# A change to a kernel

A Trainium2 kernel in raw Bass for eight cores. Each change is traced through the code before it is run; then its result is given, and at the end why.

## The inputs

From the reference program:

~~~python
kernel_name = 'mk_hybrid_d1_jaxref_1024_317c5b'
~~~

The reference program's inputs, by name, type and shape, before any split over the cores:

~~~text
L0_attn_a_x: float32 [8, 2048, 1024]
L0_attn_a_q_proj_weight: float32 [1024, 1024]
L0_attn_a_k_proj_weight: float32 [1024, 1024]
L0_attn_a_v_proj_weight: float32 [1024, 1024]
L0_attn_a_o_proj_weight: float32 [1024, 1024]
L0_attn_b_Wq: float32 [1024, 1024]
L0_attn_b_Wv: float32 [1024, 1024]
L0_attn_b_Wg: float32 [1024, 1024]
L0_attn_b_Wo: float32 [1024, 1024]
L0_attn_b_beta: float32 [16]
L0_attn_b_ln_gamma: float32 [1024]
L0_attn_b_ln_beta: float32 [1024]
L0_ffn_gw1: float32 [256, 1024]
L0_ffn_gb1: float32 [256]
L0_ffn_gw2: float32 [8, 256]
L0_ffn_gb2: float32 [8]
L0_ffn_qWm: float32 [1024, 1024]
L0_ffn_qU: float32 [8, 1024, 16]
L0_ffn_qS: float32 [8, 16]
L0_ffn_qV: float32 [8, 16, 1024]
L0_ffn_qb: float32 [1024]
L0_ffn_kWm: float32 [1024, 1024]
L0_ffn_kU: float32 [8, 1024, 16]
L0_ffn_kS: float32 [8, 16]
L0_ffn_kV: float32 [8, 16, 1024]
L0_ffn_kb: float32 [1024]
L0_ffn_vWm: float32 [1024, 1024]
L0_ffn_vU: float32 [8, 1024, 16]
L0_ffn_vS: float32 [8, 16]
L0_ffn_vV: float32 [8, 16, 1024]
L0_ffn_vb: float32 [1024]
L0_ffn_oWm: float32 [1024, 1024]
L0_ffn_oU: float32 [8, 1024, 16]
L0_ffn_oS: float32 [8, 16]
L0_ffn_oV: float32 [8, 16, 1024]
L0_ffn_ob: float32 [1024]
~~~

## The kernel

This version passes the check below. Parts that the changes do not touch are left out, as marked.

~~~python
import numpy as np
import ml_dtypes
import concourse.bass as bass
import concourse.mybir as mybir
from concourse.bass_utils import run_bass_kernel_spmd
F32 = mybir.dt.float32
BF16 = mybir.dt.bfloat16
AF = mybir.ActivationFunctionType
ALU = mybir.AluOpType
AX = mybir.AxisListType
D = 1024
T = 2048
ND = 8
NT = 16
NP = 8
DH = 64
CH = 512
# ... lines 18 to 20 left out
FFN = ("f1", "f2")
# ... lines 22 to 24 left out
    if L not in FFN:
        return t + 3
    return t + 3 if t <= 7 else t + 6
class Grp:
    def __init__(self, kind, L, args, n, w, by="v", source=None):
        self.kind, self.L, self.args = kind, L, args
        self.n, self.w, self.by, self.source = n, w, by, source
        self.done_k = None
        self.f = self.rel = self.bank = None
        self.before = None
# ... lines 35 to 37 left out
        self.tiles = []
        self.pv = self.dn = None
class Att:
    def __init__(self, L, h, p, n):
        self.L, self.h, self.p = L, h, p
        self.n = n
        self.gi = None
class Plan:
    def __init__(self):
        self.steps = []
        self.at = {}
# ... lines 49 to 52 left out
        self.banks = [7]
        self.turn = 0
# ... lines 55 to 58 left out
    def step(self, *a):
        self.steps.append(a)
    def count(self, name, key=None, n=1):
# ... lines 62 to 87 left out
    def advance(self):
        self.tick += 1
        self.flush(upto=self.tick)
    def begin(self, grp):
        bank = self.banks[self.turn % len(self.banks)]
        self.turn += 1
        grp.bank = bank
        grp.before = self.bank_user.get(bank)
        self.bank_user[bank] = grp
        self.nf += 1
        grp.f = self.nf
        self.at[("f", grp.kind, grp.L) + grp.args] = grp.f
    def atoms(self, grp, i0, i1):
        if i0 == 0:
            if grp.kind == "T":
                self.flush(key=("ln", grp.L, grp.args[0]))
            self.begin(grp)
            if grp.kind == "O" and grp.args[1] == 0:
                self.ob(grp.L, grp.args[0] + 1)
        self.step("F", grp, i0, i1)
        if i1 == grp.n:
            if grp.by == "v":
                self.nv += 1
                grp.rel = self.nv
                self.at[("v", grp.kind, grp.L) + grp.args] = grp.rel
            else:
                self.na += 1
                grp.rel = self.na
                self.at[("a", grp.kind, grp.L) + grp.args] = grp.rel
            self.step("fe", grp)
            self.after(grp)
    def after(self, grp):
        L, k, a = grp.L, grp.kind, grp.args
# ... lines 121 to 129 left out
        elif k == "O" and a[1] == 1:
            t = a[0]
            self.step("xs", L, t)
            if L != "f2":
# ... lines 134 to 144 stand in the diff
        if self.raws[L]:
            self.step("rl", L, self.raws[L].pop(0), "evicted", rel)
    def xl(self, L, t):
        self.step("xl", L, t)
    def ob(self, L, t):
        if L in FFN and t < NT:
# ... lines 151 to 161 left out
    def dense(self, items):
        for it in items:
            if isinstance(it, Grp):
                self.atoms(it, 0, it.n)
                self.advance()
            else:
                self.do(it)
# ... lines 169 to 172 left out
def build_plan():
    P = Plan()
    def o_items(L, tiles, by="v"):
        out = []
        for i, t in enumerate(tiles):
# ... lines 178 to 180 left out
            if L != "f2" and i > 1:
                out.append(Grp("T", L, (tiles[i - 2],), ND, 0.35, by))
            out.append(Grp("O", L, (t, 1), ND, 1.0))
        if L != "f2":
            out += [Grp("T", L, (x,), ND, 0.35, by) for x in tiles[-2:]]
# ... lines 186 to 192 stand in the diff
        out = []
        ek, eq = [], []
        if L in FFN:
            if k_ch and p + 1 < NP:
                ek = [Grp("EK", L, (p + 1, i), 4, 0.35) for i in range(2)]
            nh, np_ = (h, p + 1) if p + 1 < NP else (h + 1, 0)
            if nh < 2:
                eq = [Grp("EQ", L, (nh, np_, i), 4, 0.35) for i in range(2)]
        elif (h, p) != (1, NP - 1):
            nx = (h, p + 1) if p + 1 < NP else (1, 0)
            out += [("wl", L, "K") + nx, ("wl", L, "Q") + nx]
        ks = [Grp("K", L, (p, ch), ND, 1.0) for ch in k_ch]
        qs = [Grp("Q", L, (h, p, cl), ND, 1.0) for cl in range(2)]
        nk = [Grp("NK", L, (p, ch // 2), 2, 1.0, source=ks[2 * i + 1]) for i, ch in enumerate(k_ch[::2])]
        nq = Grp("NQ", L, (h, p), 2, 1.0, source=qs[1])
        for g in nk + [nq]:
            P.at[("nid", g.kind, L) + g.args] = len(P.norms)
            P.norms.append(g)
        if len(ks) == 4:
            out += ks[:3] + [nk[0], ks[3]] + ek[:1] + [qs[0]] + ek[1:] + [nk[1], qs[1], nq] + eq
        elif len(ks) == 2:
            out += ks + [qs[0], nk[0], qs[1], nq]
        else:
            out += qs + [nq] + eq
        return out
# ... lines 218 to 229 left out
    P.do = do
    def needs(g):
        k, L, a = g.kind, g.L, g.args
# ... lines 233 to 254 left out
    def attention(L, h, jobs):
        P.banks, P.turn = [7], 0
# ... lines 257 to 283 left out
        for items, by in jobs:
# ... lines 285 to 296 left out
        def ready(e, k):
            it, early = e[0], e[2]
# ... lines 299 to 303 left out
        def run(e, k, a1):
            nonlocal cur, ai, done_w, credit
            it = e[0]
# ... lines 307 to 330 left out
        def fill(k):
# ... lines 332 to 342 left out
            it = e[0]
# ... lines 344 to 351 left out
        def close(c):
            P.nd += 1
            for x in pend:
                x.dn = P.nd
            P.step("D", list(pend))
# ... lines 357 to 364 stand in the diff
            P.step("ge", c.g, c)
            P.count("cx", ("cx", L, h, c.g.p))
            for i in range(18):
# ... lines 368 to 396 left out
        P.flush(key="gn")
        overdue(len(cyc))
        for st in rest:
# ... lines 400 to 409 left out
    P.banks, P.turn = [7, 0, 1, 2, 3], 0
# ... lines 411 to 419 left out
    P.do = do_x
    kq = {(g.kind,) + g.args: g for g in kq_items("a", 0, 0, (0, 1)) if isinstance(g, Grp)}
    items = [("norm", 0), ("norm", 1)]
# ... lines 423 to 432 left out
    P.flush(upto=P.tick + 5)
# ... lines 434 to 442 left out
    for p in range(2, NP):
# ... lines 444 to 447 left out
        jobs.append((x, p))
    jobs.append((late[NT - 1] + kq_items("a", 1, 0, (2, 3)), NP))
    attention("a", 0, jobs)
    P.flush(upto=P.tick + 5)
# ... lines 452 to 459 stand in the diff
            P.atoms(g, ND - 1, ND)
            P.advance()
        P.dense(its[4:])
        P.flush(upto=P.tick + 5)
# ... lines 464 to 472 stand in the diff
        P.raws[L] = seq
        if L == "f2":
            f_pre(L)
        P.step("f_load", L, P.ncy, P.nd)
        P.count("lr", ("lr", L))
        P.count("gl", ("gl", L))
        if L == "f1":
# ... lines 480 to 506 stand in the diff
        for p in range(1, NP):
            jobs.append((kq_items(L, 0, p, (0, 1, 2, 3)), p))
        jobs.append((kq_items(L, 1, 0, ()), NP))
        attention(L, 0, jobs)
        P.flush(upto=P.tick + 5)
        second_half(L, ())
        P.flush(upto=P.tick + 5)
    def b_layer():
# ... lines 515 to 517 left out
        P.banks, P.turn = [7, 0, 1, 2, 3, 4, 5, 6], 0
# ... lines 519 to 521 left out
        for c in range(4):
            o, late = {}, []
            if c >= 1:
                its = o_items("b", list(range(4 * c - 4, 4 * c - c // 3)))
# ... lines 526 to 530 left out
            for d in range(ND):
                P.dense([Grp("bv", "b", (c, d), ND, 1.0), Grp("bq", "b", (c, d), ND, 1.0), ("ysq", c, d)])
                if c >= 1 and d < 2:
                    bap(c - 1, 6 + d)
                P.dense(o.get(d, []))
# ... lines 536 to 543 stand in the diff
                P.count("bz", ("bz", c, d))
                if d % 2:
                    P.count("bzg", ("bzg", c, d))
# ... lines 547 to 549 left out
                    bap(c, d - 2)
                if d % 2 and late:
                    P.dense([late.pop(0)])
# ... lines 553 to 559 stand in the diff
    tail("f2")
    return P
def _mk_consts():
# ... lines 563 to 577 left out
class Eng:
# ... lines 579 to 581 left out
    def wait_ge(self, sem, v):
        if v and v > self.seen.get(sem.name, 0):
            self.seen[sem.name] = v
            self.e.wait_ge(sem, v)
def build_program():
    nc = bass.Bass("TRN2", target_bir_lowering=False)
    P = build_plan()
    at = P.at
    dr = {}
    def din(name, shape, dtype=F32):
        dr[name] = nc.dram_tensor(name, shape, dtype, kind="ExternalInput")
    din("xin", [T, D])
    for w in ("aWv", "aWo", "fWv", "fWo", "bWo"):
        din(w, [D, D])
# ... lines 596 to 602 stand in the diff
    din("fbk", [128, 8])
    din("fbv", [128, D])
    din("fbo", [128, D])
    din("gw1", [128, ND * 256])
# ... lines 607 to 616 left out
    dr["y"] = nc.dram_tensor("y", [T, D], F32, kind="ExternalOutput")
    dr["Xs"] = nc.dram_tensor("Xs", [T, D], F32, kind="Internal")
# ... lines 619 to 622 left out
    KT = sb("KT", [128, 16384], BF16)
    VT = sb("VT", [128, 16384], BF16)
    W1 = sb("W1", [128, 8192], BF16)
# ... lines 626 to 649 left out
    def misc(n):
        a = MISC[:, mo[0]:mo[0] + n]
        mo[0] += n
        return a
    RING = [misc(1024) for _ in range(NRING)]
    QT = [misc(1024) for _ in range(2)]
    KS = misc(1024)
    QS = misc(1024)
    RAWB = [misc(2048) for _ in range(2)]
# ... lines 659 to 673 stand in the diff
    YQ = [MISC[:, 8192 + d * 512:8192 + (d + 1) * 512] for d in range(ND)]
    ST = [MISC[:, 12288 + i * 1024:12288 + (i + 1) * 1024].bitcast(F32) for i in range(2)]
    BM = [MISC[:, 14336 + i * 1024:14336 + (i + 1) * 1024].bitcast(F32) for i in range(4)]
    Z1 = [MISC[:, 18432 + i * 1024:18432 + (i + 1) * 1024].bitcast(F32) for i in range(2)] + PVF
# ... lines 678 to 680 left out
    PSD = [nc.alloc_psum_tensor(f"psd{i}", [128, 1024], F32) for i in range(2)]
    PSX = [nc.alloc_psum_tensor(f"psx{i}", [128, 512], F32) for i in range(4)]
    BK = [PSD[0][:, 0:512], PSD[0][:, 512:1024], PSD[1][:, 0:512], PSD[1][:, 512:1024],
# ... lines 684 to 689 left out
    def xt(L, dt, t0, n):
        return xcol(ARENA[L][0], dt, t0, n)
# ... lines 692 to 709 left out
    sem = nc.alloc_semaphore
    sSC, sPV, sDN, sFL = sem("t_score"), sem("t_pv"), sem("t_den"), sem("t_grp")
    aEX, aGE, aYQ, aGT, aBS = (sem("s_exp"), sem("s_grp"),
                                         sem("s_ysq"), sem("s_gate"), sem("s_bst"))
    vFE, vGE, vCX, vLN, vXN, vPR, vGT, vBS, vBA, vSF = (
        sem("v_grp"), sem("v_pvout"), sem("v_ctx"), sem("v_stat"), sem("v_xn"), sem("v_pool"),
        sem("v_gate"), sem("v_bst"), sem("v_bap"), sem("v_self"))
# ... lines 717 to 728 stand in the diff
    gNG, gRS, gSF = sem("g_guard"), sem("g_rstd"), sem("g_self")
    aLM = sem("s_lam")
    aSF = sem("s_self")
# ... lines 732 to 737 left out
    for st in P.steps:
        if st[0] == "xl":
            s_ = slot(st[1], st[2])
            n["xl"][s_] += 16
            dv[("xl", st[1], st[2])] = n["xl"][s_]
        elif st[0] == "xs":
            s_ = slot(st[1], st[2])
            n["xs"][s_] += 16
# ... lines 746 to 767 stand in the diff
        if s_ < 2:
            return RAW[s_]
# ... lines 770 to 776 stand in the diff
        return ARE[ARENA[L][1]][:, 8192 + 3 * 2048:16384].bitcast(F32)
    NGV, NGA = 16, 3
    def gate_v(L, n_):
        return (at[("gate", L)] - 1) * NGV + n_
    with nc.Block("main") as blk:
        @blk.tensor
        def _(t_):
            t = Eng(t_)
            mm = t_.matmul
            gates = [0]
            def operands(g):
                L, a, k = g.L, g.args, g.kind
                if g.before is not None:
                    if g.before.by == "v":
# ... lines 791 to 797 stand in the diff
                    for tt in range(hi + 1):
                        if ("v", "T", prev, tt) in at:
                            t.wait_ge(vFE, at[("v", "T", prev, tt)])
                        else:
                            t.wait_ge(aGE, at[("a", "T", prev, tt)])
                if k in ("NK", "NQ", "bs"):
                    t.wait_ge(dCO, NCO)
                if k == "V":
# ... lines 806 to 812 stand in the diff
                        key = ("v", e, L, a[0], 1) if k == "K" else ("v", e, L, a[0], a[1], 1)
                        t.wait_ge(vFE, at[key])
                    else:
                        h = (a[1] // 2) if k == "K" else a[0]
                        p = a[0] if k == "K" else a[1]
                        n_ = at[("wl", L, k, h, p)]
                        t.wait_ge(dWL[k][(n_ - 1) % 2], 16 * ((n_ - 1) // 2 + 1))
                elif k == "NK":
# ... lines 821 to 829 stand in the diff
                elif k == "O":
                    if L == "b":
                        t.wait_ge(dWL["O"], 32)
                    else:
                        t.wait_ge(vCX, at[("cx", L, a[0] // 8, NP - 2)])
                        if L == "a":
                            t.wait_ge(dWL["O"], 16)
                        else:
                            t.wait_ge(vFE, at[("v", "EO", L, 7, 1)])
# ... lines 839 to 841 left out
                elif k == "bs":
                    if a[1] == 0:
                        t.wait_ge(vFE, at[("v", "bq", "b", a[0], 7)])
                    else:
                        t.wait_ge(aYQ, 8 * a[0] + 8)
            def atom(g, i):
                L, a, k, o = g.L, g.args, g.kind, BK[g.bank]
# ... lines 849 to 856 stand in the diff
                    return mm(o, w[:, i * 128:(i + 1) * 128], xt(L, i, ch * CH, CH), start=st, stop=sp)
                if k == "Q":
                    h, p, cl = a
                    w = QS if L in FFN else QS2[(at[("wl", L, "Q", h, p)] - 1) % 2]
                    return mm(o, w[:, i * 128:(i + 1) * 128],
                              xt(L, i, h * 1024 + cl * CH, CH), start=st, stop=sp)
# ... lines 863 to 872 stand in the diff
                    p = a[0] if k == "EK" else a[1]
                    b = 4 * a[-1] + i
                    return mm(o[:, i * 128:(i + 1) * 128], LVT[x][:, b * 128:(b + 1) * 128],
# ... lines 876 to 888 left out
                if k == "bs":
                    c, w = a
                    src = YB[c % 2][i] if w == 0 else YQ[i]
                    return mm(o, ONES[:], src, start=st, stop=sp)
            for st in P.steps:
                if st[0] == "F":
# ... lines 895 to 897 left out
                    for i in range(st[2], st[3]):
                        if g.kind in ("bv", "bq", "bg") and g.args[0] == 0 and i == 0:
                            if g.kind == "bg":
                                t.wait_ge(dBG, 16 * ND)
                            else:
# ... lines 903 to 908 stand in the diff
                    if st[3] == g.n:
                        ins.then_inc(sFL, 1)
                elif st[0] == "att_on":
                    t.wait_ge(vFE, st[1])
                    t.wait_ge(aGE, st[2])
                elif st[0] == "att_off":
                    t.wait_ge(aEX, st[1])
                    t.wait_ge(vFE, st[2])
                elif st[0] == "b_begin":
                    t.wait_ge(vCX, at[("cx", "f1", 1, NP - 1)])
                elif st[0] == "S":
# ... lines 920 to 922 left out
                    t.wait_ge(vFE, at[("v", "Q", L, h, p, 1)])
                    t.wait_ge(vFE, at[("v", "K", L, p, c.tk // 4)])
# ... lines 925 to 934 left out
                elif st[0] == "PV":
                    c = st[1]
                    g = c.g
                    if c.tk == 0:
                        t.wait_ge(vFE, max(at[("v", "V", g.L, m, j)]
                                           for m in range(g.n) for j in range(2)))
                    va = VT[:, c.tk * 1024 + g.p * 128:c.tk * 1024 + (g.p + 1) * 128]
                    for (cl, s, msk, ti) in c.tiles:
                        if c.tk == 0 and g.gi > 1:
                            t.wait_ge(vGE, 3 * (g.gi - 1) - 2 + cl)
# ... lines 945 to 953 left out
                    ins.then_inc(sPV, 1)
                elif st[0] == "D":
                    if st[1][0].tk == 0 and st[1][0].g.gi > 1:
                        t.wait_ge(vGE, 3 * (st[1][0].g.gi - 1))
                    for c in st[1]:
                        g = c.g
                        for (cl, s, _, ti) in c.tiles:
                            r = RING[(ti - 1) % NRING]
                            lastk = c.tk == g.n - 1 - (4 if (g.L == "a" and cl == 0) else 0)
                            for hd in range(2):
                                q0 = 64 * cl + 32 * hd
                                ins = mm(DENB[q0:q0 + 32, s:CH], ONES[:, 0:32],
# ... lines 966 to 978 stand in the diff
                    for dt in range(ND):
                        o = BK[4][:, 16 + dt:17 + dt]
                        mm(o, ACC[src][:, dt * 128:(dt + 1) * 128], ONESF[:], start=True, stop=False)
                        mm(o, xn(src, NT - 2)[:, dt * 128:(dt + 1) * 128], ONES[:, 0:1],
                           start=False, stop=False)
# ... lines 984 to 995 stand in the diff
                                 GW2[:, i * 8:(i + 1) * 8], start=(i == 0), stop=(i == 1))
                    ins.then_inc(sGA, 1)
                    gates[0] += 1
        @blk.scalar
        def _(s_):
# ... lines 1001 to 1003 left out
            s_.dma_start(IDENTB[:], dr["IDENTB"][:]).then_inc(dID, 16)
            for dst, name in consts:
                s_.dma_start(dst, dr[name][:]).then_inc(dCO, 16)
            s.wait_ge(dCO, NCO)
            for st in P.steps:
                if st[0] == "E":
# ... lines 1010 to 1014 left out
                    for (cl, q0, _, ti) in c.tiles:
                        s.wait_ge(sSC, ti)
                        if ti > NRING:
                            o = at[("tile", ti - NRING)]
                            s.wait_ge(sPV, o.pv)
# ... lines 1020 to 1024 left out
                elif st[0] == "fe" and st[1].by == "a":
                    g = st[1]
                    L, a = g.L, g.args
                    s.wait_ge(sFL, g.f)
                    if g.kind == "T":
                        nx = NEXT[L]
                        src = BK[g.bank].bitcast(BF16).rearrange("p (a n) -> p a n", a=ND)
                        o = (a[0] // 8) * 8192 + (a[0] % 8) * 128
# ... lines 1033 to 1038 stand in the diff
                            s.wait_ge(vBA, at[("ba", c - 2, d)])
                        s_.activation(GT[c % 2][d], BK[g.bank], AF.Silu).then_inc(aGE, 1)
                elif st[0] == "b_begin":
                    s_.activation(LAM[:], BETA, AF.Sigmoid).then_inc(aLM, 1)
                elif st[0] == "ysq":
                    _, c, d = st
                    s.wait_ge(vFE, at[("v", "bq", "b", c, d)])
                    if c >= 1:
                        s.wait_ge(sFL, at[("f", "bs", "b", c - 1, 1)])
                    s_.activation(YQ[d], YB[c % 2][d], AF.Square).then_inc(aYQ, 1)
                elif st[0] == "bz":
                    _, c, d = st
# ... lines 1051 to 1056 left out
                elif st[0] == "bst":
                    c = st[1]
                    s.wait_ge(vBS, 2 * c + 1)
                    s_.activation(BM[1], BM[1], AF.Ln, bias=EPSC).then_inc(aSF, 1)
                    nself[0] += 1
                    s.wait_ge(aSF, nself[0])
                    s_.activation(BM[2], BM[1], AF.Exp, scale=-0.5).then_inc(aBS, 1)
                elif st[0] == "gate":
# ... lines 1065 to 1069 left out
                    s.wait_ge(vGT, gates[0] * NGV + 4)
                    s_.activation(SM[:, 32:40], SM[:, 16:24], AF.Exp, bias=SM[:, 31:32]).then_inc(aGT, 1)
                    gates[0] += 1
        @blk.vector
        def _(v_):
# ... lines 1075 to 1086 left out
            for st in P.steps:
                if st[0] == "att_on":
                    v.wait_ge(dCO, NCO)
                if st[0] == "fe" and st[1].by == "v":
                    g = st[1]
                    L, a, k, o = g.L, g.args, g.kind, BK[g.bank]
                    v.wait_ge(sFL, g.f)
# ... lines 1094 to 1121 left out
                            join()
                            ins = v_.tensor_tensor(KMX[:, p:p + 1], KMX[:, p:p + 1], KMX[:, 13:14],
                                                   ALU.max)
                    elif k == "NQ":
# ... lines 1126 to 1134 stand in the diff
                    elif k in ("EK", "EQ"):
                        i = a[-1]
                        h, p = (0, a[0]) if k == "EK" else (a[0], a[1])
                        key = (L, (k[1], h, p))
                        v.wait_ge(dRW[rawslot[key]], rawval[key])
# ... lines 1140 to 1149 left out
                    elif k == "T":
                        nx = NEXT[L]
                        src = o.bitcast(BF16).rearrange("p (a n) -> p a n", a=ND)
# ... lines 1153 to 1165 left out
                    elif k == "bq":
                        c, d = a
                        v.wait_ge(vFE, at[("v", "bv", "b", c, d)])
                        if c >= 2:
                            v.wait_ge(sFL, at[("f", "bs", "b", c - 2, 0)])
# ... lines 1171 to 1208 left out
                elif st[0] == "ln1":
                    _, L, tt = st
# ... lines 1211 to 1220 left out
                elif st[0] == "ln2":
                    _, L, tt = st
# ... lines 1223 to 1230 left out
                elif st[0] == "bz" and st[2] % 2 == 0:
                    _, c, d = st
                    n_ = at[("bz", c, d)]
# ... lines 1234 to 1248 left out
                elif st[0] == "bap":
                    _, c, d = st
# ... lines 1251 to 1260 left out
                elif st[0] == "gate":
# ... lines 1262 to 1264 left out
                    def gi_(ins):
                        nv_[0] += 1
                        ins.then_inc(vGT, 1)
                    def gj():
                        v.wait_ge(vGT, nv_[0])
# ... lines 1270 to 1292 left out
                    for i, x in ((2, "v"), (1, "k"), (0, "q")):
                        key = (L, "U" + x)
                        v.wait_ge(dRW[rawslot[key]], rawval[key])
                        gi_(v_.tensor_scalar(LU[x], raw(key), SM[:, 60 + i:61 + i], None, ALU.mult))
                    gates[0] += 1
                elif st[0] == "o_load" and st[1] in FFN:
# ... lines 1299 to 1305 stand in the diff
            g = Eng(g_)
            n_self = 2
            g_.memset(PWR[:, 0:1], -0.5).then_inc(gSF, 1)
            g_.memset(PWR[:, 1:2], 0.5).then_inc(gSF, 1)
            g.wait_ge(gSF, n_self)
            for st in P.steps:
                if st[0] == "rs":
                    _, L, tt = st
# ... lines 1314 to 1320 left out
                elif st[0] == "pr":
                    _, L, tt = st
# ... lines 1323 to 1329 left out
                elif st[0] == "bz" and st[2] % 2:
                    _, c, d = st
                    n_ = at[("bz", c, d)]
                    g.wait_ge(vBS, 2 * c + 2)
                    if n_ > 4:
                        g.wait_ge(vBA, n_ - 4)
                    z = Z1[d % 4]
                    n_self += 1
                    g_.tensor_mul(z, YB[c % 2][d], BM[2]).then_inc(gSF, 1)
                    g.wait_ge(gSF, n_self)
                    g_.tensor_sub(z, z, BM[3]).then_inc(gZ, 1)
                elif st[0] == "neg":
                    _, L, h, q, grp = st
# ... lines 1343 to 1354 left out
                if st[0] == "wl":
                    _, L, x, h, p = st[1]
# ... lines 1357 to 1368 left out
                    else:
                        n_ = at[st[1]]
                        if n_ > 2:
                            h2, p2 = divmod(n_ - 3, NP)
                            if x == "K":
                                g.wait_ge(sFL, at[("f", "K", "a", p2, 2 * h2 + 1)])
                            else:
                                g.wait_ge(sFL, at[("f", "Q", "a", h2, p2, 1)])
                        dst = (KS2 if x == "K" else QS2)[(n_ - 1) % 2]
                        g_.dma_start(dst, dr["aWk" if x == "K" else "aWq"][p]
                                     ).then_inc(dWL[x][(n_ - 1) % 2], 16)
                elif st[0] == "sq":
                    _, L, x = st[:3]
                    if x == "K":
                        p, ch = st[3:]
                        nid, i = at[("nid", "NK", L, p, ch // 2)], ch % 2
                        src = KT[:, p * 2048 + ch * CH:p * 2048 + (ch + 1) * CH]
                        g.wait_ge(vFE, at[("v", "K", L, p, ch)])
                    else:
                        h, p, cl = st[3:]
                        nid, i = at[("nid", "NQ", L, h, p)], cl
                        src = QT[at[("att", L, h, p)] % 2][:, cl * CH:(cl + 1) * CH]
                        g.wait_ge(vFE, at[("v", "Q", L, h, p, cl)])
                    if nid >= 2:
                        g.wait_ge(sFL, P.norms[nid - 2].f)
                    o = (nid % 2) * 1024 + i * CH
                    g_.tensor_mul(SQ[:, o:o + CH], src, src).then_inc(gSQ, 1)
# ... lines 1396 to 1403 left out
                elif st[0] == "ob":
                    _, L, tt = st
                    g.wait_ge(dCO, NCO)
                    g.wait_ge(dXL[slot(L, tt)], dv[("xl", L, tt)])
                    g_.tensor_add(xo(L, tt), xo(L, tt), OB).then_inc(gOB, 1)
                elif st[0] == "f_load":
                    L = st[1]
# ... lines 1411 to 1426 stand in the diff
                    x = "bv" if q < 4 else "bq"
                    for d in range(2 * (q % 4), 2 * (q % 4) + 2):
                        g_.dma_start(BW[x][:, d * 1024:(d + 1) * 1024],
                                     dr["bW" + x[1]][d]).then_inc(dBW[d], 16)
                elif st[0] == "b_load":
                    g.wait_ge(sPV, st[1])
# ... lines 1433 to 1437 left out
        def _(p_):
            p = Eng(p_)
            for st in P.steps:
                if st[0] == "xl":
                    _, L, tt = st
# ... lines 1443 to 1445 left out
                    else:
                        if L == "b":
                            p.wait_ge(sFL, at[("f", "bg", "b", 1, 7)] if tt >= 8 else at[("f", "bv", "b", 0, 0)])
                        else:
                            p.wait_ge(sFL, at[("base", L)])
# ... lines 1451 to 1455 left out
                        if slot(L, tt) >= 3:
                            p.wait_ge(sFL, at[("f", "Q", L, 1, NP - 1, 1)])
                        if L == "b" and tt < 3:
                            for t0 in (11, 12, 13):
                                p.wait_ge(dXS[slot("f1", t0)], dv[("xs", "f1", t0)])
                                p.wait_ge(vXN, at[("ln2", "f1", t0)])
# ... lines 1462 to 1466 left out
                elif st[0] == "xs":
                    _, L, tt = st
                    p.wait_ge(vFE, at[("v", "O", L, tt, 1)])
                    p_.dma_start(dr[DST[L]][tt * 128:(tt + 1) * 128, :], xo(L, tt)
                                 ).then_inc(dXS[slot(L, tt)], 16)
                elif st[0] == "f_load":
                    L = st[1]
                    p.wait_ge(sPV, st[2])
                    p.wait_ge(sDN, st[3])
                    if L == "f2":
                        p.wait_ge(sFL, at[("f", "bq", "b", 3, 7)])
                    p_.dma_start(GW1, dr["gw1"][:]).then_inc(dGL, 16)
                elif st[0] == "vb":
                    _, L, done = st
                    p.wait_ge(sFL, at[done])
                    p_.dma_start(vbias(L), dr["fbv"][:]).then_inc(dGL, 16)
                elif st[0] == "rl":
# ... lines 1484 to 1491 stand in the diff
                            p.wait_ge(vFE, at[("v", "bq", "b", 3, 7)])
                    else:
# ... lines 1494 to 1501 stand in the diff
                        src = dr["fW" + key[0].lower()][key[2]]
                    s_ = rawslot[(L, key)]
                    p_.dma_start(rawplace(L, s_), src).then_inc(dRW[s_], 16)
# ... lines 1505 to 1507 left out
def host_inputs(inp):
    c = np.ascontiguousarray
    def a(name):
        return np.asarray(inp[name], dtype=np.float32)
# ... lines 1512 to 1520 left out
    d["fWk"] = slices(a("L0_ffn_kWm"))
    d["fWq"] = slices(a("L0_ffn_qWm"))
    d["bWo"] = c(a("L0_attn_b_Wo").T)
# ... lines 1524 to 1531 stand in the diff
    d["fbv"] = c(np.tile(a("L0_ffn_vb").reshape(1, D), (128, 1)))
    d["fbo"] = c(np.tile(a("L0_ffn_ob").reshape(1, D), (128, 1)))
    d["gw1"] = c(a("L0_ffn_gw1").T.reshape(8, 128, 256).transpose(1, 0, 2).reshape(128, 2048))
# ... lines 1535 to 1553 left out
~~~

## The check

Each version is built for the chip and then run in the instruction-level simulator with its race detector on. The run must end, and the outputs must be finite and agree with the reference within bounds. A version can fail by a data race, a semaphore race, a deadlock, NaN or inf, wrong values, a read of memory that it has not written, or a refusal by the build. The simulator fills memory that was never written with NaN and refuses most reads of bytes that still belong to an earlier tile.

## Change 1, to the kernel above

~~~diff
--- before.py
+++ after.py
@@ -134,11 +134,8 @@
                 self.norm(L, t)
             else:
                 self.load_next(L, t)
-        elif k == "EV" and a[1] == 1:
-            if a[0] >= 6:
-                self.raw_next(L, grp.rel)
-            elif a[0] >= 1:
-                self.step("rl", L, ("O", a[0] - 1), "evicted", grp.rel)
+        elif k == "EO" and a[1] == 1 and a[0] < 2:
+            self.step("rl", L, ("O", a[0] + 6), "evicted", grp.rel)
         elif k in ("EK", "EQ") and a[-1] == 1:
             self.raw_next(L, grp.rel)
     def raw_next(self, L, rel):
@@ -186,7 +183,7 @@
         return out
     def f_pre(L):
         done = ("f", "Q", "a", 1, NP - 1, 1) if L == "f1" else ("f", "bg", "b", 3, 7)
-        for key in ("Uv", "Uk", "Uq", ("V", 6), ("V", 7)):
+        for key in ("Uv", "Uk", "Uq", ("K", 0, 0), ("Q", 0, 0)):
             P.step("rl", L, key, "projected", done)
         P.step("vb", L, done)
     def kq_items(L, h, p, k_ch):
@@ -357,8 +354,8 @@
             pend.clear()
             if not c.last:
                 return
-            if h == 1 and L == "a" and c.g.p < 6:
-                P.step("rl", "f1", ("V", c.g.p), "scored", c.pv)
+            if h == 1 and L == "a" and c.g.p < 4:
+                P.step("vw", "f1", c.g.p, c.pv)
             if h == 1 and L == "f1":
                 P.step("bw", c.g.p, c.pv)
             P.flush(key="gn")
@@ -452,8 +449,11 @@
     do(("wl", "a", "O", 0, 0))
     second_half("a", (2, 3))
     P.flush(upto=P.tick + 5)
-    def o_dense(L, tiles):
+    def o_dense(L, tiles, xv=None):
         its = o_items(L, tiles, "a")
+        if xv:
+            x = [Grp("XV", xv, (c,), ND, 1.0, "a") for c in range(3)]
+            its = its[:-2] + [x[0], its[-2], x[1], x[2], its[-1]]
         for g in its[:4]:
             P.atoms(g, 0, ND - 1)
         for g in its[:4]:
@@ -464,9 +464,9 @@
     def tail(L):
         P.banks, P.turn = [7, 0, 1, 2, 3], 0
         P.step("att_off", P.nt, P.nv)
-        o_dense(L, list(range(8, NT)))
+        o_dense(L, list(range(8, NT)), "f1" if L == "a" else None)
     def ffn(L):
-        seq = [x for p in range(NP) for x in (("K", 0, p), ("Q", 0, p))] + [("Q", 1, 0), ("Q", 1, 1)]
+        seq = [x for p in range(1, NP) for x in (("K", 0, p), ("Q", 0, p))] + [("Q", 1, 0), ("Q", 1, 1)]
         for p in range(1, NP):
             if p + 1 < NP:
                 seq.append(("Q", 1, p + 1))
@@ -480,27 +480,36 @@
             tail("a")
         else:
             b_tail()
+        P.banks, P.turn = [7, 0, 1, 2, 3], 0
         P.count("gate", ("gate", L))
-        P.step("gate", L, P.nv, P.na, P.ng)
-        P.step("rl", L, "Uo", "gate", 13)
-        P.step("rl", L, ("O", 5), "gate", 14)
-        P.step("rl", L, ("O", 6), "gate", 15)
-        P.dense([Grp("EV", L, (blk, j), 1, 1.0) for blk in range(ND) for j in range(2)])
+        vs = [Grp("V", L, (m, j), ND + 1, 1.0) for m in range(NT) for j in range(2)]
+        P.step("gt", L, 1, P.nv, P.na, P.ng)
+        P.dense([Grp("XV", L, (3,), ND, 1.0, "a")])
+        P.step("gate", L)
+        P.step("gt", L, 2)
+        for g in vs[:2]:
+            P.atoms(g, 0, ND)
+        P.step("gt", L, 3)
+        for g in vs[2:5]:
+            P.atoms(g, 0, ND)
+        for key, n in ((("O", 0), 1), (("O", 1), 2), (("O", 2), 2), ("Uo", 13), (("O", 3), 14), (("O", 4), 15)):
+            P.step("rl", L, key, "gate", n)
+        for g in vs[:5]:
+            P.atoms(g, ND, ND + 1)
+            P.advance()
+        P.dense([Grp("EK", L, (0, i), 4, 0.35) for i in range(2)])
+        P.dense([Grp("EQ", L, (0, 0, i), 4, 0.35) for i in range(2)])
+        P.dense(vs[5:10])
         P.count("ol", ("ol", L))
         P.step("o_load", L)
-        P.step("rl", L, ("O", 7), "gate", 16)
+        P.step("rl", L, ("O", 5), "gate", 16)
         items = []
-        items += [Grp("EK", L, (0, i), 4, 0.35) for i in range(2)]
-        items += [Grp("EQ", L, (0, 0, i), 4, 0.35) for i in range(2)]
-        for m in range(NT):
-            items += [Grp("V", L, (m, j), ND, 1.0) for j in range(2)]
         eo = [[Grp("EO", L, (blk, j), 1, 1.0) for j in range(2)] for blk in range(ND)]
-        for it in kq_items(L, 0, 0, (0, 1, 2, 3)):
-            items.append(it)
-            if it.kind in ("K", "Q") and eo:
+        for i, g in enumerate(vs[10:]):
+            items.append(g)
+            if i >= 6 and i % 2 == 0:
                 items += eo.pop(0)
-        for x in eo:
-            items += x
+        items += kq_items(L, 0, 0, (0, 1, 2, 3))
         P.dense(items)
         P.flush(upto=P.tick + 5)
         jobs = []
@@ -536,8 +545,8 @@
             if c == 0:
                 P.step("o_load", "b")
             if c == 3:
-                for blk in range(6):
-                    P.step("rl", "f2", ("V", blk), "projected", ("f", "bq", "b", 3, 7))
+                for q in range(4):
+                    P.step("vw", "f2", q, None)
             P.dense([Grp("bs", "b", (c, 0), ND, 1.0), Grp("bs", "b", (c, 1), ND, 1.0)])
             P.step("bst", c)
             for d in range(ND):
@@ -553,7 +562,7 @@
         bap(3, 6)
         bap(3, 7)
     def b_tail():
-        o_dense("b", list(range(11, NT)))
+        o_dense("b", list(range(11, NT)), "f2")
     ffn("f1")
     b_layer()
     ffn("f2")
@@ -596,7 +605,7 @@
     for w in ("aWk", "aWq", "fWk", "fWq", "bWq", "bWv", "bWg"):
         din(w, [NP, 128, D])
     for x in "qkvo":
-        din(f"fVT{x}", [128, D])
+        din(f"fV{x}", [128, D])
         din(f"fU{x}", [128, D])
     din("fS", [128, 4])
     din("fbq", [128, 8])
@@ -659,15 +668,19 @@
     RAW = [a.bitcast(F32) for a in RAWB]
     LVT = {x: misc(1024) for x in "kqv"}
     LU = {x: misc(1024) for x in "kqv"}
-    LVT["o"], LU["o"] = LVT["v"], LU["v"]
+    LVT["o"] = LVT["v"]
     SQ = misc(2048)
     DN = misc(1024).bitcast(F32)
-    PVF = [misc(1024).bitcast(F32) for _ in range(2)]
+    PVB16 = [misc(1024) for _ in range(2)]
+    PVF = [a.bitcast(F32) for a in PVB16]
+    LU["o"] = PVB16[0]
     RB = [misc(1024).bitcast(F32) for _ in range(2)]
     OB = misc(2048).bitcast(F32)
     KS2 = [KS, RAWB[0][:, 0:1024]]
     QS2 = [QS, RAWB[1][:, 0:1024]]
     GW1 = KT[:, 12288:16384].bitcast(F32)
+    VW = KT[:, 0:8192]
+    PX = KT[:, 8192:10240]
     ACC = {"a": MISC[:, 17408:19456].bitcast(F32), "b": MISC[:, 20480:22528].bitcast(F32)}
     YB = [[MISC[:, i * 4096 + d * 512:i * 4096 + (d + 1) * 512] for d in range(ND)]
           for i in range(2)]
@@ -717,12 +730,13 @@
     gMK, gSQ, gOB = sem("g_mask"), sem("g_sq"), sem("g_ob")
     dXL = [sem(f"d_xl{i}") for i in range(6)]
     dXS = [sem(f"d_xs{i}") for i in range(6)]
-    dRW = [sem(f"d_raw{i}") for i in range(11)]
+    dRW = [sem(f"d_raw{i}") for i in range(8)]
     dWL = {"V": [sem("d_wv0"), sem("d_wv1")], "O": sem("d_wo"), "K": [sem("d_wk0"), sem("d_wk1")],
            "Q": [sem("d_wq0"), sem("d_wq1")]}
     dCO, dLR, dOL, dGL = sem("d_const"), sem("d_lr"), sem("d_ol"), sem("d_gl")
     dID = sem("d_ident")
     dBG = sem("d_bg")
+    dVW = sem("d_vw")
     dBW = [sem(f"d_bw{d}") for d in range(ND)]
     sGA = sem("t_gate")
     gPR, gZ, aZ, vZ = sem("g_pool"), sem("g_z"), sem("s_z"), sem("v_z")
@@ -746,22 +760,20 @@
             dv[("xs", st[1], st[2])] = n["xs"][s_]
     xs_end = n["xs"]
     rawslot, rawval = {}, {}
-    cntr = [0] * 11
-    places = {"Uv": 2, "Uk": 3, "Uq": 4, "Uo": 2, ("V", 6): 0, ("V", 7): 1}
-    places.update({("V", b): 5 + b for b in range(6)})
-    places.update({("O", b): 6 + b for b in range(5)})
-    places.update({("O", 5): 3, ("O", 6): 4, ("O", 7): 2})
+    cntr = [0] * 8
+    places = {"Uv": 2, "Uk": 3, "Uq": 4, "Uo": 2}
+    places.update({("O", b): s_ for b, s_ in enumerate((5, 6, 7, 3, 4, 2, 5, 6))})
     turn = 0
     for st in P.steps:
         if st[0] == "rl":
             key = (st[1], st[2])
+            if st[2] == ("K", 0, 0):
+                turn = 0
             if st[2] in places:
                 s_ = places[st[2]]
             else:
                 s_ = turn % 2
                 turn += 1
-            if st[2] == ("V", 6):
-                turn = 0
             cntr[s_] += 16
             rawslot[key], rawval[key] = s_, cntr[s_]
     def rawplace(L, s_):
@@ -770,7 +782,7 @@
         if s_ < 5:
             o = 8192 + (s_ - 2) * 2048
             return ARE[ARENA[L][1]][:, o:o + 2048].bitcast(F32)
-        return KT[:, (s_ - 5) * 2048:(s_ - 4) * 2048].bitcast(F32)
+        return KT[:, s_ * 2048:(s_ + 1) * 2048].bitcast(F32)
     def raw(key):
         return rawplace(key[0], rawslot[key])
     def vbias(L):
@@ -791,7 +803,7 @@
                         t.wait_ge(vFE, g.before.rel)
                     else:
                         t.wait_ge(aGE, g.before.rel)
-                if k in ("V", "K", "Q", "bv", "bq", "bg"):
+                if k in ("V", "XV", "K", "Q", "bv", "bq", "bg"):
                     prev = {"a": "x", "f1": "a", "b": "f1", "f2": "b"}[L]
                     hi = {"V": lambda: a[0], "K": lambda: 4 * a[1] + 3,
                           "Q": lambda: 8 * a[0] + 4 * a[2] + 3}.get(k, lambda: 4 * a[0] + 3)()
@@ -806,7 +818,9 @@
                     if L == "a":
                         t.wait_ge(dWL["V"][a[1]], 16)
                     else:
-                        t.wait_ge(vFE, at[("v", "EV", L, 7, 1)])
+                        t.wait_ge(dVW, 64 * at[("gate", L)])
+                elif k == "XV":
+                    t.wait_ge(dLR, 48 * at[("lr", L)])
                 elif k in ("K", "Q"):
                     if L in FFN:
                         e = "E" + k
@@ -821,9 +835,9 @@
                     t.wait_ge(gSQ, at[("sqk", L, a[0], 2 * a[1] + 1)])
                 elif k == "NQ":
                     t.wait_ge(gSQ, at[("sqq", L, a[0], a[1], 1)])
-                elif k in ("EV", "EK", "EQ"):
+                elif k in ("EK", "EQ"):
                     t.wait_ge(dLR, 48 * at[("lr", L)])
-                    t.wait_ge(vGT, gate_v(L, {"EV": 13, "EK": 14, "EQ": 15}[k]))
+                    t.wait_ge(vGT, gate_v(L, {"EK": 14, "EQ": 15}[k]))
                 elif k == "EO":
                     t.wait_ge(dOL, 16 * at[("ol", L)])
                     t.wait_ge(vGT, gate_v(L, 16))
@@ -849,8 +863,11 @@
                 st, sp = i == 0, i == g.n - 1
                 if k == "V":
                     m, j = a
+                    if i == ND:
+                        return mm(o, PX[:, m * 128:(m + 1) * 128], LU["v"][:, j * 512:(j + 1) * 512],
+                                  start=st, stop=sp)
                     return mm(o, xt(L, i, m * 128, 128),
-                              W1[:, i * 1024 + j * 512:i * 1024 + (j + 1) * 512], start=st, stop=sp)
+                              (VW if L in FFN else W1)[:, i * 1024 + j * 512:i * 1024 + (j + 1) * 512], start=st, stop=sp)
                 if k == "K":
                     p, ch = a
                     w = KS if L in FFN else KS2[(at[("wl", L, "K", ch // 2, p)] - 1) % 2]
@@ -863,10 +880,12 @@
                 if k in ("NK", "NQ"):
                     b = (at[("nid", k, L) + a] % 2) * 1024 + i * CH
                     return mm(o, ONES[:], SQ[:, b:b + CH], start=st, stop=sp)
-                if k == "EV" or k == "EO":
+                if k == "XV":
+                    return mm(o, LVT["v"][:, i * 128:(i + 1) * 128], xt(L, i, a[0] * CH, CH),
+                              start=st, stop=sp)
+                if k == "EO":
                     b, j = a
-                    x = "v" if k == "EV" else "o"
-                    return mm(o, LVT[x][:, b * 128:(b + 1) * 128], LU[x][:, j * 512:(j + 1) * 512],
+                    return mm(o, LVT["o"][:, b * 128:(b + 1) * 128], LU["o"][:, j * 512:(j + 1) * 512],
                               start=st, stop=sp)
                 if k == "EK" or k == "EQ":
                     x = "k" if k == "EK" else "q"
@@ -903,6 +922,9 @@
                                 t.wait_ge(dBW[g.args[1]], 32)
                         if g.kind == "O" and g.L == "b":
                             t.wait_ge(vBA, at[("ba", g.args[0] // 4, i)])
+                        elif g.kind == "V" and i == ND:
+                            t.wait_ge(aGE, at[("a", "XV", g.L, g.args[0] // 4)])
+                            t.wait_ge(vGT, gate_v(g.L, 13))
                         elif g.kind == "O" and i == ND - 1:
                             t.wait_ge(vCX, at[("cx", g.L, g.args[0] // 8, NP - 1)])
                         ins = atom(g, i)
@@ -966,13 +988,13 @@
                                          r[:, hd * CH + s:(hd + 1) * CH],
                                          start=(c.tk == 0), stop=lastk, tile_position=(0, q0))
                     ins.then_inc(sDN, 1)
-                elif st[0] == "gate":
+                elif st[0] == "gt" and st[2] == 1:
                     L = st[1]
                     src = "a" if L == "f1" else "b"
                     t.wait_ge(dGL, 32 * at[("gl", L)])
-                    t.wait_ge(vFE, st[2])
-                    t.wait_ge(aGE, st[3])
-                    t.wait_ge(vGE, 3 * st[4])
+                    t.wait_ge(vFE, st[3])
+                    t.wait_ge(aGE, st[4])
+                    t.wait_ge(vGE, 3 * st[5])
                     t.wait_ge(vSF, 2)
                     t.wait_ge(gPR, at[("pr", src, NT - 3)])
                     t.wait_ge(vXN, at[("ln2", src, NT - 1)])
@@ -984,12 +1006,14 @@
                         ins = mm(o, xn(src, NT - 1)[:, dt * 128:(dt + 1) * 128], ONES[:, 0:1],
                                  start=False, stop=True)
                     ins.then_inc(sGA, 1)
+                elif st[0] == "gt" and st[2] == 2:
                     t.wait_ge(vGT, gates[0] * NGV + 1)
                     for i in range(2):
                         for dt in range(ND):
                             ins = mm(BK[4][:, i:i + 1], GW1[:, dt * 256 + i * 128:dt * 256 + (i + 1) * 128],
                                      SM[:, dt:dt + 1], start=(dt == 0), stop=(dt == ND - 1))
                     ins.then_inc(sGA, 1)
+                elif st[0] == "gt":
                     t.wait_ge(aGT, gates[0] * NGA + 2)
                     for i in range(2):
                         ins = mm(BK[5][:, 0:8], SM[:, 8 + i:9 + i].broadcast_to([128, 128]),
@@ -1033,6 +1057,8 @@
                         dst = ARE[ARENA[nx][0]][:, (a[0] // 8) * 8192:(a[0] // 8 + 1) * 8192].rearrange(
                             "p (a n) -> p a n", a=ND)[:, :, (a[0] % 8) * 128:(a[0] % 8 + 1) * 128]
                         s_.copy(dst, src).then_inc(aGE, 1)
+                    elif g.kind == "XV":
+                        s_.copy(PX[:, a[0] * CH:(a[0] + 1) * CH], BK[g.bank]).then_inc(aGE, 1)
                     elif g.kind == "bg":
                         c, d = a
                         if c >= 2:
@@ -1126,9 +1152,9 @@
                         h, p = a
                         col = 16 + (at[("att", L, h, p)] - 1) % 16
                         ins = v_.reduce_max(KMX[:, col:col + 1], o, AX.X)
-                    elif k in ("EV", "EO"):
+                    elif k == "EO":
                         b, j = a
-                        key = (L, ("V" if k == "EV" else "O", b))
+                        key = (L, ("O", b))
                         v.wait_ge(dRW[rawslot[key]], rawval[key])
                         ins = v_.tensor_add(W1[:, b * 1024 + j * 512:b * 1024 + (j + 1) * 512], o,
                                             raw(key)[:, j * 512:(j + 1) * 512])
@@ -1299,7 +1325,6 @@
                     L = st[1]
                     key = (L, "Uo")
                     v.wait_ge(dRW[rawslot[key]], rawval[key])
-                    v.wait_ge(sFL, at[("f", "EV", L, 7, 1)])
                     v_.tensor_scalar(LU["o"], raw(key), SM[:, 63:64], None, ALU.mult).then_inc(vGT, 1)
         @blk.gpsimd
         def _(g_):
@@ -1411,16 +1436,25 @@
                     if L == "f2":
                         g.wait_ge(vBA, at[("ba", 3, 7)])
                     for x in "vkq":
-                        g_.dma_start(LVT[x], dr[f"fVT{x}"][:]).then_inc(dLR, 16)
+                        g_.dma_start(LVT[x], dr[f"fV{x}"][:]).then_inc(dLR, 16)
                 elif st[0] == "o_load" and st[1] in FFN:
                     L = st[1]
-                    g.wait_ge(sFL, at[("f", "EV", L, ND - 1, 1)])
-                    g_.dma_start(LVT["o"], dr["fVTo"][:]).then_inc(dOL, 16)
+                    g.wait_ge(sFL, at[("f", "XV", L, 3)])
+                    g_.dma_start(LVT["o"], dr["fVo"][:]).then_inc(dOL, 16)
                 elif st[0] == "o_load":
                     g.wait_ge(sFL, at[("f", "O", "f1", NT - 1, 1)])
                     g_.dma_start(W1[:].rearrange("q (i j) -> q i j", i=ND),
                                  dr["bWo"][:].rearrange("(i q) j -> q i j", q=128)
                                  ).then_inc(dWL["O"], 16)
+                elif st[0] == "vw":
+                    _, L, q, pv = st
+                    if L == "f1":
+                        g.wait_ge(sPV, pv)
+                    else:
+                        g.wait_ge(sFL, at[("f", "bv", "b", 3, 7)])
+                    g_.dma_start(VW[:, q * 2048:(q + 1) * 2048].rearrange("q (i j) -> q i j", i=2),
+                                 dr["fWv"][q * 256:(q + 1) * 256, :].rearrange("(i q) j -> q i j", q=128)
+                                 ).then_inc(dVW, 16)
                 elif st[0] == "bw":
                     _, q, pv = st
                     g.wait_ge(sPV, pv)
@@ -1484,8 +1518,6 @@
                     _, L, key, why, n_ = st
                     if why == "gate":
                         p.wait_ge(vGT, gate_v(L, n_))
-                    elif why == "scored":
-                        p.wait_ge(sPV, n_)
                     elif why == "projected":
                         p.wait_ge(sFL, at[n_])
                         if L == "f2":
@@ -1494,8 +1526,6 @@
                         p.wait_ge(vFE, n_)
                     if key[0] == "U":
                         src = dr["f" + key][:]
-                    elif key[0] == "V":
-                        src = dr["fWv"][key[1] * 128:(key[1] + 1) * 128, :]
                     elif key[0] == "O":
                         src = dr["fWo"][key[1] * 128:(key[1] + 1) * 128, :]
                     else:
@@ -1524,8 +1554,9 @@
     for x in "qvg":
         d["bW" + x] = slices(a("L0_attn_b_W" + x))
     for x in "qkvo":
-        d[f"fVT{x}"] = c(a(f"L0_ffn_{x}V").reshape(128, D))
+        d[f"fV{x}"] = c(a(f"L0_ffn_{x}V").reshape(128, D))
         d[f"fU{x}"] = c(a(f"L0_ffn_{x}U").transpose(0, 2, 1).reshape(128, D))
+    d["fVv"] = c(d["fVv"].reshape(128, 8, 128).transpose(2, 1, 0).reshape(128, D))
     d["fS"] = c(np.stack([a(f"L0_ffn_{x}S").reshape(128) for x in "qkvo"], axis=1))
     d["fbq"] = c(a("L0_ffn_qb").reshape(8, 128).T)
     d["fbk"] = c(a("L0_ffn_kb").reshape(8, 128).T)
~~~

### Trace

1. Hunks in order.
 - `after`: EV branch gone; EO(0,1) and EO(1,1) queue O6 and O7.
 - `f_pre`: loads K00/Q00 instead of V6/V7.
 - `close`: `vw` for p<4 replaces `rl` V.
 - `o_dense`/`tail`: XV groups 0..2 before, between and after the last T groups.
 - `ffn`: `seq` from p=1, gate split into `gt` 1/2/3, V groups of n=9, five in flight, EK/EQ and EO moved.
 - `b_layer`, `b_tail`: four `vw`, XV for f2.
 - Buffers: LU["o"] moves to PVB16[0]; VW=KT[0:8192]; PX=KT[8192:10240]; raw slots 5..7 become KT[10240:16384].
 - Semaphores: dRW has 8 entries, dVW is new.
 - Waits and atoms for XV/V; ACT copy to PX; EV waits removed; host layout of fVv.

2. Arithmetic. The old EV made W[in,out] from lhsT = V[r,in] and rhs = U[r,out]. XV block i needs lhsT [in,r]. `reshape(128, 8, 128).transpose(2, 1, 0)` gives [in, i, r], so columns i*128.. hold exactly that. XV output is [r, 512 tokens], copied to PX[:, c*512]. Atom 8 of V(m,j) takes PX[:, m*128:+128] as lhsT and LU["v"][:, j*512:+512], giving tokens by outputs. The scale is still in LU. Only fVv is relaid; k, q and o keep [r,in], which EK, EQ and EO need.

3. VW load. Could it overwrite K still being scored? DMA q covers KT[q*2048:(q+1)*2048], K of p=q. It waits `sPV` for that last cycle, and scores precede PV on TensorE, whose matmuls complete in order. The rearrange puts row block 2q+i at column (2q+i)*1024, as V reads `i * 1024 + j * 512`. The f32 to bf16 cast is issued from GpSimd, where casts belong. Four DMAs of 16 give 64, and V waits `64 * at[("gate", L)]`: 64 then 128. Each wait is for the full sum, and f2's loads follow bv(3,7), far beyond f1's wait.

4. Could GpSimd block on `vw` for ever? The step stands after the PV it waits for, in the place where `bw` already stands for f1. PE needs nothing later on the GpSimd list to reach it.

5. f2 and KT. `bw` q<4 waits for PV of p=q and loads bv, q>=4 loads bq; this points to bv in KT[0:8192] and bq in the upper half, though BW's definition is left out. `vw` waits bv(3,7). PX is written by ACT after `sFL` of XV, which follows bq(3,7) on TensorE. Both regions are free.

6. XV operands. Chunk c waits T tiles 0..4c+3. Chunk 2 needs T11: for tail a it precedes `its[-2]`=T14, and for b_tail with tiles 11..15 T11 is emitted at i=2. XV3 needs T15 and comes after the tail. LVT["v"] is covered by `dLR` 48 per load. The f2 `f_load` on GpSimd waits vBA (3,7) before the LVT loads.

7. Gate. `gt` 1 carries nv, na, ng as st[3..5], and PE reads those indices. `gt` 2 waits vGT base+1, `gt` 3 waits aGT base+2, and `gates[0]` rises only in the last. Between them run XV3 and V atoms 0..7. ACT evicts XV3 before `gate`, so no cycle with aGT. The hidden unpacking of the shortened "gate" step on ACT and VectorE cannot be seen.

8. Banks: turn 0 gives XV3 bank 7, then vs0..vs4 = 0,1,2,3,7. vs4 waits ACT's release of XV3. The gate uses banks 4 and 5, which `gt` 1 has drained through vFE and aGE, including b_tail's eight-bank rotation. Five open groups sit in five different banks, so no `first_mm` clears another's bits. PSUM collision of a group with the earlier group on its bank is closed by the `g.before` waits.

9. Last V atom: `aGE` XV chunk m//4 and `vGT` 13. m=0: chunk 0; m=15: XV3. LU["v"] is complete at 13. VectorE's gate needs only sGA, aGT and the U loads, all ahead, so the atoms cannot block it.

10. Raw slots. Slot 5 (O0) after vGT 1: PE has passed all attention or bq reads. Slots 6 and 7 overlay GW1, columns 12288..16383, and load after vGT 2. GW1 is read by `gt` 2. Is vGT 2 after it? PE needs count 1 for the mean; the next vector result should consume the hidden layer or logits, hence sGA 2 or 3. The exact line is left out. ACT's Exp wait on count 4 fits logits, maximum and negation being 2..4.

11. Uo in slot 2 after 13; O3 in slot 3 after 14; O4 in slot 4 after 15; O5 in slot 2 after 16. O6 goes to slot 5 after EO(0,1), O7 to slot 6 after EO(1,1). Counts in f1: dRW[5] 16 then 32, each preceded by VectorE's wait for the former. Loads for each slot are serialized.

12. K/Q ring: f_pre resets turn at ("K",0,0), so K00→0 and Q00→1; EK(0,1) queues K01→0 and EQ(0,0,1) queues Q01→1. `seq` starting at p=1 keeps this aligned. The RAW bytes are those V6/V7 had, with the same "projected" wait.

13. EO and LU["o"]. vs[10:] has 22 groups; i=6,8,...,20 pops eight pairs, all blocks. LU["o"] no longer shares LU["v"], so dropping the EV wait is sound: V keeps reading LU["v"] meanwhile. PVF[0]'s next writer is the attention eviction, after EO on PE. The LVT["v"] overwrite waits `sFL` XV3, its last reader. EO evicts into W1, which FFN V no longer reads; O of the previous layer is earlier on PE.

14. K after V: K(0,ch) is evicted into KT[0:2048], part of VW. The eviction waits K's sFL and every V matmul is earlier in TensorE order. PX falls at p=4, slots 5 and 6 at p=5 and 6, after EO's reads on VectorE.

15. Sync queue: O0, O1, O2, Uo, O3, O4, K01, Q01, O5 wait on 1,2,2,13,14,15, two evictions, 16. Vector's o_load needs Uo only, and EK(0) needs K00, already loaded. No cycle.

16. Weighing: no printed line fails. The riskiest new access is O1/O2 landing on GW1 at vGT 2, closed by the gate chain sGA → VectorE, subject to the hidden lines. Next is the VW overlay on K, closed by `g.wait_ge(sPV, pv)`. The forecast is a pass.

Verdict before the run: it passes the check (chance of passing: 80 in 100).

### Result

The version passed the check.

## Why change 1 passed

A near version failed with a data race:

~~~text
PsumBankConflict: PSUM bank conflict (core 0): Activation READ(psx0) and the earlier PE WRITE(psx0) both use PSUM bank 4, partitions 0-31, and nothing orders them: the earlier instruction is PE instruction #9170 and engine Activation is only synchronized with PE instructions through #9154.
Prior Instruction I-11056 :  PE Matmult out=[dt.float32@psx0_set:[[512, 128], [1, 512]]] in=[dt.bfloat16@KT_set+7680:[[16384, 128], [1, 512]], dt.bfloat16@XB_set+7168:[[16384, 128], [1, 128]]] start_tensor_calc=False stop_tensor_calc=False tile_size=(128, 128) tile_position=(0, 0) 
[cut]
~~~

From that version to this one:

~~~diff
--- before.py
+++ after.py
@@ -481,4 +481,5 @@
         else:
             b_tail()
+        P.banks, P.turn = [7, 0, 1, 2, 3], 0
         P.count("gate", ("gate", L))
         vs = [Grp("V", L, (m, j), ND + 1, 1.0) for m in range(NT) for j in range(2)]
~~~

The gate scratch uses `BK[4]` and `BK[5]`, and after the change XV3 and the first V atoms run on TensorE inside the gate chain. The layer before f2 rotates over eight banks, and `b_tail` never narrows that. The line `P.banks, P.turn = [7, 0, 1, 2, 3], 0` keeps the interleaved groups out of banks 4 and 5: XV3 takes 7, then V takes 0, 1, 2, 3, 7. Older users of banks 4 and 5 are drained by `t.wait_ge(vFE, st[3])` and `t.wait_ge(aGE, st[4])`.

The near version lacks only that line. Its message names a PE write to psx0 with operands KT+7680 and XB+7168. That is atom 7 of V(0,1): 7*1024+512 and 7*1024. V(0,1) had therefore drawn bank 4 while ScalarE had still to read the gate's result there. #9170 is 16 after #9154, which is likely the last `gt` 2 matmul, followed by eight atoms each of V(0,0) and V(0,1). The reading ACT line is not printed.

The rule comes from the message and the Trainium skill's PSUM page: two engines on one bank and quadrant need an ordering. In the kernel before the change, EV followed the whole gate and waited on vGT 13, so no group ran inside it.

On a chip. No chip run of this version is shown, and a pass in the simulator leaves that open.

The trace in hindsight. Step 8 decided it: banks 7, then 0, 1, 2, 3, 7, with 4 and 5 left to the gate, even after `b_tail`. Step 1 is false: "before, between and after the last T groups"; x[0] precedes T14, x[1] and x[2] lie between T14 and T15, and none follows T15. Step 6 holds when its "it" is read as T11, which precedes T14; chunk 2 itself stands between T14 and T15. Steps 7 and 10 rested on left-out gate lines on ScalarE and VectorE; the pass settles those doubts for the simulator only.

To carry over. When matmul groups are moved between the parts of a chain that uses fixed PSUM banks, work out each group's bank from the rotation it inherits on every path, here the eight-bank one left by `b_layer`, and check that it misses the chain's banks.
